# A change to a kernel

A Trainium2 kernel in Tile. Each change is traced through the code before it is run; then its result is given, and at the end why.

## The inputs

From the reference program:

~~~python
kernel_name = 'mk_macaron_d1_jaxref_r4_a65c74'
~~~

The reference program's inputs, by name, type and shape:

~~~text
L0_attn_x: float32 [8, 1024, 256]
L0_attn_gamma_h: float32 [256]
L0_attn_wq_h: float32 [256, 512]
L0_attn_wkv_h: float32 [256, 1024]
L0_attn_wo_h: float32 [512, 256]
L0_attn_ln_g: float32 [256]
L0_attn_ln_b: float32 [256]
L0_attn_wqkv_l: float32 [256, 1536]
L0_attn_wo_l: float32 [512, 256]
L0_attn_rt_q: float32 [256]
L0_attn_rt_kv: float32 [256]
L0_ffn_router_w: float32 [256, 8]
L0_ffn_router_b: float32 [8]
L0_ffn_W1: float32 [8, 256, 128]
L0_ffn_b1: float32 [8, 128]
L0_ffn_W2: float32 [8, 128, 256]
L0_ffn_b2: float32 [8, 256]
~~~

## The kernel

This version passes the check below. Lines that stand in the diff are not repeated here, as marked.

~~~python
# ... lines 1 to 3 stand in the diff
from concourse import mybir
from concourse.bass import ts
from concourse.masks import make_identity
# ... lines 7 to 16 stand in the diff
KD = D // P
E, FE = 8, 128
H, DH, W = 8, 64, 64
INNER = H * DH
KI = INNER // P
NSEL = 256
HALF = 512
NPAD = N + 2 * W
# ... lines 25 to 30 stand in the diff
    tc: tile.TileContext,
    x: bass.AP,
    gamma_h: bass.AP,
    wq_h: bass.AP,
    wkv_h: bass.AP,
    wo_h: bass.AP,
    ln_g: bass.AP,
    ln_b: bass.AP,
    wqkv_l: bass.AP,
    wo_l: bass.AP,
    rt: bass.AP,
    router_w: bass.AP,
    router_b: bass.AP,
    w1: bass.AP,
    b1: bass.AP,
    w2: bass.AP,
    b2: bass.AP,
    out: bass.AP,
# ... lines 49 to 100 stand in the diff
    nc.gpsimd.affine_select(
        out=later,
        in_=later,
        compare_op=ALU.is_gt,
        fill=0.0,
        base=0,
# ... lines 107 to 133 stand in the diff
    def evict(dst, src):
        flip[0] ^= 1
        if flip[0]:
            nc.vector.tensor_copy(dst, src)
        else:
# ... lines 139 to 144 stand in the diff
        ve = two.tile([P, NT], F32, tag="ve", name=f"ve_{n}")
        rstd = two.tile([P, NT], F32, tag="rstd", name=f"rstd_{n}")
        for t in range(NT):
            nc.vector.bn_stats(st[:, t, :], src[:, t, :])
            nc.vector.bn_aggr(mv[:, t, :], st[:, t, :])
        nc.vector.tensor_scalar_add(ve, mv[:, :, 1], EPS)
        nc.gpsimd.tensor_tensor(rstd, ve, mhalf, op=ALU.pow)
        return mv, rstd
    def normalise(dst, src, mv, rstd, t):
# ... lines 154 to 287 stand in the diff
            for j in range(2):
                if mask is not None:
                    nc.tensor.matmul(
                        sim[:, j, :, :], half, mask, start=True, stop=False
                    )
                r = slice(j * DH, (j + 1) * DH)
                for c in range(2):
                    nc.tensor.matmul(
                        sim[:, j, c, :],
                        qT[r, 2 * g + c, q0 : q0 + P],
                        kT[r, 2 * g + c, k0 : k0 + 2 * P],
                        start=(mask is None),
                        stop=(mask is None or c == 1),
                    )
            nmax = three.tile([P, 4], F32, tag="nmax", name=f"nmax_{n}_{g}")
            nc.vector.tensor_reduce(
                nmax.rearrange("p (c j) -> p c j", c=2),
                sim.rearrange("p j c k -> p c j k"),
                axis=AX.X,
                op=ALU.max,
                negate=True,
            )
            a = two.tile([P, 4, 2 * P], F32, tag="a", name=f"a_{n}_{g}")
            asum = three.tile([P, 4], F32, tag="asum", name=f"asum_{n}_{g}")
# ... lines 312 to 318 stand in the diff
                        bias=nmax[:, i : i + 1],
                        accum_out=asum[:, i : i + 1],
                    )
            nc.vector.reciprocal(asum, asum)
            aT = []
            for kc in range(2):
                pa = bank(f"pa_{n}_{g}_{kc}")
                for i in range(4):
                    nc.tensor.transpose(pa[:, ts(i, P)], a[:, i, ts(kc, P)], ident)
                at = two.tile([P, 4, P], F32, tag=f"at{kc}", name=f"at_{n}_{g}_{kc}")
                evict(at.rearrange("p i q -> p (i q)"), pa)
                aT.append(at)
            for i in range(4):
                hh = slice((4 * g + i) * DH, (4 * g + i + 1) * DH)
                for kc in range(2):
                    nc.tensor.matmul(
                        pav[:, hh],
                        aT[kc][:, i, :],
                        v(kc)[:, hh],
                        start=(kc == 0),
                        stop=(kc == 1),
                    )
            quad = slice(4 * g * DH, 4 * (g + 1) * DH)
            nc.vector.tensor_tensor(
                lo[:, quad].rearrange("p (i d) -> p i d", d=DH),
                pav[:, quad].rearrange("p (i d) -> p i d", d=DH),
                asum.unsqueeze(2).to_broadcast([P, 4, DH]),
                op=ALU.mult,
            )
# ... lines 348 to 361 stand in the diff
                    1.0,
                    rt_sb[:, r, :],
                    op0=ALU.mult,
                    op1=ALU.mult,
                    accum_out=sc[:, r, t : t + 1],
                )
        n2 = two.tile([P, NT], F32, tag="n2", name=f"n2_{n}")
        nc.vector.tensor_tensor(n2, mv[:, :, 0], mv[:, :, 0], op=ALU.mult)
        nc.vector.tensor_tensor(n2, n2, mv[:, :, 1], op=ALU.add)
        nc.vector.tensor_scalar(n2, n2, float(D), 1e-24, op0=ALU.mult, op1=ALU.max)
        rn = two.tile([P, NT], F32, tag="rn", name=f"rn_{n}")
        nc.gpsimd.tensor_tensor(rn, n2, mhalf, op=ALU.pow)
        for t in range(NT):
            nc.vector.tensor_scalar_mul(x1[:, t, :], x1[:, t, :], rn[:, t : t + 1])
        rbuf = big.tile([P, BIG], F32, tag="big", name=f"rbuf_{n}")
        for r in range(2):
            for hf in range(2):
                pr = bank(f"pr_{n}_{r}_{hf}")
                for i in range(4):
                    t = 4 * hf + i
                    nc.tensor.matmul(
                        pr[:, ts(i, P)],
                        sc[:, r, t : t + 1].to_broadcast([P, P]),
                        ident,
                        start=True,
                        stop=True,
                    )
                evict(rbuf[:, r * N + hf * HALF : r * N + (hf + 1) * HALF], pr)
        above = two.tile([P, 2, NT], F32, tag="above", name=f"above_{n}")
        tied = two.tile([P, 2, NT], F32, tag="tied", name=f"tied_{n}")
        for r in (1, 0):
            row = rbuf[:, r * N : (r + 1) * N]
            for t in range(NT):
                s = sc[:, r, t : t + 1]
                j1 = two.tile([P, N], BF16, tag="cmp", name=f"cmp1_{n}_{r}_{t}")
                nc.vector.tensor_scalar(
                    j1,
                    row,
                    s,
                    0.0,
                    op0=ALU.is_gt,
                    op1=ALU.add,
                    accum_out=above[:, r, t : t + 1],
                )
                j2 = two.tile([P, N], BF16, tag="cmp", name=f"cmp2_{n}_{r}_{t}")
                nc.vector.scalar_tensor_tensor(
                    j2[:, t * P :],
                    row[:, t * P :],
                    s,
                    later[:, : N - t * P],
                    op0=ALU.is_equal,
                    op1=ALU.mult,
                    accum_out=tied[:, r, t : t + 1],
                )
        rank = two.tile([P, 2, NT], F32, tag="rank", name=f"rank_{n}")
        nc.vector.tensor_tensor(rank, above, tied, op=ALU.add)
        hbuf = big.tile([P, BIG], F32, tag="big", name=f"hbuf_{n}")
        zT = hbuf[:, :1024].rearrange("p (r k c) -> p r k c", r=2, k=KD)
        hqT = hbuf[:, 1024:2048].rearrange("p (c q) -> p c q", c=KI)
        hkT = hbuf[:, 2048:3072].rearrange("p (c q) -> p c q", c=KI)
        hv = hbuf[:, 3072:4096].rearrange("p (c i) -> p c i", c=2)
        hot = {}
        for r in (1, 0):
            hot[r] = rbuf[:, r * 2048 : (r + 1) * 2048].rearrange("p (t j) -> p t j", t=NT)
            for t in range(NT):
                nc.vector.tensor_scalar(
                    hot[r][:, t, :], iota_s, rank[:, r, t : t + 1], None, op0=ALU.is_equal
                )
            for k in range(KD):
                pz = bank(f"pz_{n}_{r}_{k}")
                for t in range(NT):
                    nc.tensor.matmul(
                        pz[:, :NSEL],
                        x1[:, t, ts(k, P)],
                        hot[r][:, t, :],
                        start=(t == 0),
                        stop=(t == NT - 1),
                    )
                nc.vector.tensor_scalar_mul(
                    zT[:, r, k, :], pz[:, :NSEL], gam16[:, k : k + 1]
                )
        hotT = one.tile([P, 2, N], F32, tag="hotT", name=f"hotT_{n}")
        for jc in range(2):
            for hf in range(2):
                pp = bank(f"pp_{n}_{jc}_{hf}")
                for i in range(4):
                    nc.tensor.transpose(
                        pp[:, ts(i, P)], hot[0][:, 4 * hf + i, ts(jc, P)], ident
                    )
                evict(hotT[:, jc, ts(hf, HALF)], pp)
        for c in range(KI):
            pq = bank(f"pq_{n}_{c}")
            for k in range(KD):
                nc.tensor.matmul(
                    pq[:, :NSEL],
                    wq_sb[:, k, ts(c, P)],
                    zT[:, 0, k, :],
                    start=(k == 0),
                    stop=(k == KD - 1),
                )
            nc.scalar.mul(hqT[:, c, :], pq[:, :NSEL], DH**-0.5)
            pk = bank(f"pk_{n}_{c}")
            for k in range(KD):
                nc.tensor.matmul(
                    pk[:, :NSEL],
                    wkv_sb[:, k, ts(c, P)],
                    zT[:, 1, k, :],
                    start=(k == 0),
                    stop=(k == KD - 1),
                )
            nc.vector.tensor_copy(hkT[:, c, :], pk[:, :NSEL])
        for jc in range(2):
            pv = bank(f"pv_{n}_{jc}")
            for k in range(KD):
                nc.tensor.matmul(
                    pv,
                    zT[:, 1, k, ts(jc, P)],
                    wkv_sb[:, k, INNER:],
                    start=(k == 0),
                    stop=(k == KD - 1),
                )
            evict(hv[:, jc, :], pv)
        ho = one.tile([P, 2, D], F32, tag="ho", name=f"ho_{n}")
        for qt in range(2):
            loT = attend(
                hqT, qt * P, hkT, 0, lambda kc: hv[:, kc, :], None, f"{n}h{qt}"
            )
            pho = bank(f"pho_{n}_{qt}")
            for c in range(KI):
                nc.tensor.matmul(
                    pho[:, :D],
                    loT[:, c, :],
                    woh_sb[:, c, :],
                    start=(c == 0),
                    stop=(c == KI - 1),
# ... lines 497 to 509 stand in the diff
        ho, hotT = heavy(x1, mv, n)
        v = big.tile([P, BIG], F32, tag="big", name=f"v_{n}")
        v = v.rearrange("p (s i) -> p s i", i=INNER)
        kT = big.tile([P, BIG], F32, tag="big", name=f"kT_{n}")
        kT = kT.rearrange("p (c m) -> p c m", c=KI)
        qT = big.tile([P, BIG], F32, tag="big", name=f"qT_{n}")
        qT = qT[:, : KI * N].rearrange("p (c m) -> p c m", c=KI)
        for s in range(NT + 1):
            pv = bank(f"lv_{n}_{s}")
            for k in range(KD):
                nc.tensor.matmul(
                    pv,
                    xT[:, k, ts(s, P)],
                    wqkv_sb[:, k, 2 * INNER :],
                    start=(k == 0),
                    stop=(k == KD - 1),
                )
            evict(v[:, s, :], pv)
        KC = NPAD // 3
        for c in range(KI):
            for m in range(3):
                pk = bank(f"lk_{n}_{c}_{m}")
                for k in range(KD):
                    nc.tensor.matmul(
                        pk[:, :KC],
                        wqkv_sb[:, k, INNER + c * P : INNER + (c + 1) * P],
                        xT[:, k, ts(m, KC)],
                        start=(k == 0),
                        stop=(k == KD - 1),
                    )
                evict(kT[:, c, ts(m, KC)], pk[:, :KC])
            for hf in range(2):
                pq = bank(f"lq_{n}_{c}_{hf}")
                for k in range(KD):
                    nc.tensor.matmul(
                        pq,
                        wqkv_sb[:, k, ts(c, P)],
                        xT[:, k, W + hf * HALF : W + (hf + 1) * HALF],
                        start=(k == 0),
# ... lines 549 to 554 stand in the diff
                qT,
                t * P,
# ... lines 557 to 563 stand in the diff
            for c in range(KI):
                nc.tensor.matmul(
                    po[:, :D], loT[:, c, :], wol_sb[:, c, :], start=(c == 0), stop=False
                )
            for jc in range(2):
                nc.tensor.matmul(
                    po[:, :D],
                    hotT[:, jc, ts(t, P)],
                    ho[:, jc, :],
# ... lines 573 to 589 stand in the diff
    from concourse.bass_utils import run_bass_kernel_spmd
    def rows(a):
        a = np.asarray(a)
        return a.reshape(-1, P, a.shape[-1]).transpose(1, 0, 2)
    def column(a):
        return np.asarray(a).reshape(-1, P).T
    at = {k[len("L0_attn_") :]: v for k, v in inputs.items() if k.startswith("L0_attn_")}
    ff = {k[len("L0_ffn_") :]: v for k, v in inputs.items() if k.startswith("L0_ffn_")}
    given = {
        "x": at["x"],
        "gamma_h": column(at["gamma_h"]),
        "wq_h": rows(at["wq_h"]),
        "wkv_h": rows(at["wkv_h"]),
        "wo_h": rows(at["wo_h"]),
        "ln_g": column(at["ln_g"]),
        "ln_b": column(at["ln_b"]),
        "wqkv_l": rows(at["wqkv_l"]),
        "wo_l": rows(at["wo_l"]),
        "rt": np.stack([np.asarray(at["rt_q"]), np.asarray(at["rt_kv"])]),
        "router_w": rows(ff["router_w"]),
        "router_b": ff["router_b"],
        "w1": np.asarray(ff["W1"]).reshape(E, KD, P, FE).transpose(2, 1, 0, 3),
        "b1": np.asarray(ff["b1"]).T,
        "w2": np.asarray(ff["W2"]).transpose(1, 0, 2),
        "b2": ff["b2"],
    }
    nc = bacc.Bacc("TRN2", target_bir_lowering=False, num_devices=1)
    arrays, args = {}, []
    for name, a in given.items():
        a = np.ascontiguousarray(a)
        arrays[f"in_{name}"] = a
        args.append(
            nc.dram_tensor(f"in_{name}", a.shape, mybir.dt.from_np(a.dtype), kind="ExternalInput").ap()
        )
    args.append(nc.dram_tensor("out_x", (B, N, D), F32, kind="ExternalOutput").ap())
    with tile.TileContext(nc) as tc:
        macaron(tc, *args)
    r = run_bass_kernel_spmd(nc, [arrays], core_ids=[0])
    return r.results[0]["out_x"]
~~~

## The check

Each version is built for the chip and then run in the instruction-level simulator with its race detector on. The run must end, and the outputs must be finite and agree with the reference within bounds. A version can fail by a data race, a semaphore race, a deadlock, NaN or inf, wrong values, a read of memory that it has not written, or a refusal by the build. The simulator fills memory that was never written with NaN and refuses most reads of bytes that still belong to an earlier tile. Tile gives a tile its slot at its first write; tiles of one tag take their slots in the order in which the code first writes them, while other ready work may be reordered; a deadlock over slots is found when the kernel is built.

## Change 1, to the kernel above

~~~diff
--- before.py
+++ after.py
@@ -1,3 +1,4 @@
+import math
 from contextlib import ExitStack
 import concourse.bass as bass
 import concourse.tile as tile
@@ -7,10 +8,15 @@
 from concourse._compat import with_exitstack
 F32 = mybir.dt.float32
 BF16 = mybir.dt.bfloat16
+I32 = mybir.dt.int32
 AF = mybir.ActivationFunctionType
 ALU = mybir.AluOpType
 AX = mybir.AxisListType
 PSUM = bass.MemoryType.PSUM
+DRAM = bass.MemoryType.DRAM
+SP = mybir.EngineType.SP
+SYNC = mybir.DependencyInfo(mybir.DependencyClass.Sync, mybir.DependencyReason.DATA)
+ISSUE = mybir.DependencyInfo(mybir.DependencyClass.NoSync, mybir.DependencyReason.DATA)
 P = 128
 B, N, D = 8, 1024, 256
 NT = N // P
@@ -25,6 +31,10 @@
 BIG = 4608
 EPS = 1e-5
 MASKED = -(2.0**100)
+G = 2
+GT = G * NT
+NS = 40
+WROW = KD * FE + D + 1
 @with_exitstack
 def macaron(
     ctx: ExitStack,
@@ -49,52 +59,49 @@
 ):
     nc = tc.nc
     cons = ctx.enter_context(tc.tile_pool(name="cons", bufs=1))
-    hpool = ctx.enter_context(tc.tile_pool(name="h", bufs=2))
+    rows = ctx.enter_context(tc.tile_pool(name="rows", bufs=2))
     big = ctx.enter_context(tc.tile_pool(name="big", bufs=3))
     one = ctx.enter_context(tc.tile_pool(name="one", bufs=1))
     two = ctx.enter_context(tc.tile_pool(name="two", bufs=2))
     three = ctx.enter_context(tc.tile_pool(name="three", bufs=3))
     psim = ctx.enter_context(tc.tile_pool(name="psim", bufs=2, space=PSUM))
     pmm = ctx.enter_context(tc.tile_pool(name="pmm", bufs=4, space=PSUM))
-    def load_h(b):
-        h = hpool.tile([P, NT, D], F32, tag="h", name=f"h{b}")
-        src = x[b].rearrange("(t p) d -> p t d", p=P)
-        for i in range(2):
-            nc.sync.dma_start(out=h[:, ts(i, NT // 2), :], in_=src[:, ts(i, NT // 2), :])
-        return h
-    h_next = load_h(0)
+    dram = ctx.enter_context(tc.tile_pool(name="dram", bufs=1, space=DRAM))
+    slots = ctx.enter_context(tc.tile_pool(name="slots", bufs=3, space=DRAM))
+    h_a = dram.tile([B, N, D], F32, tag="h_a", name="h_a")
+    h_b = dram.tile([B, N, D], F32, tag="h_b", name="h_b")
+    wpk = dram.tile([E, P, WROW], F32, tag="wpk", name="wpk")
+    def by_tile(src, b):
+        return src[b].rearrange("(t p) d -> p t d", p=P)
     def load(src, name):
         t = cons.tile(list(src.shape), F32, tag=name, name=name)
         nc.scalar.dma_start(out=t, in_=src)
         return t
     rw_sb = load(router_w, "rw_sb")
-    b1_sb = load(b1, "b1_sb")
-    b2_sb = load(b2, "b2_sb")
     rb_sb = cons.tile([P, E], F32, tag="rb_sb", name="rb_sb")
     nc.scalar.dma_start(out=rb_sb, in_=router_b.partition_broadcast(P))
-    w1_sb = load(w1, "w1_sb")
-    w2_sb = load(w2, "w2_sb")
-    rt_sb = cons.tile([P, 2, D], F32, tag="rt_sb", name="rt_sb")
-    nc.scalar.dma_start(out=rt_sb, in_=rt.partition_broadcast(P))
-    lng_sb = load(ln_g, "lng_sb")
-    lnb_sb = load(ln_b, "lnb_sb")
-    gam_sb = load(gamma_h, "gam_sb")
-    wq_sb = load(wq_h, "wq_sb")
-    wkv_sb = load(wkv_h, "wkv_sb")
-    woh_sb = load(wo_h, "woh_sb")
-    wqkv_sb = load(wqkv_l, "wqkv_sb")
-    wol_sb = load(wo_l, "wol_sb")
+    wpk_p = wpk.rearrange("e p c -> p e c")
+    for k in range(KD):
+        nc.scalar.dma_start(out=wpk_p[:, :, ts(k, FE)], in_=w1[:, k, :, :])
+    nc.scalar.dma_start(out=wpk_p[:, :, KD * FE : KD * FE + D], in_=w2)
+    with nc.allow_non_contiguous_dma(reason="one bias for each expert and feature"):
+        nc.scalar.dma_start(out=wpk_p[:, :, WROW - 1], in_=b1)
     ident = cons.tile([P, P], F32, tag="ident", name="ident")
     make_identity(nc, ident)
     mhalf = cons.tile([P, NT], F32, tag="mhalf", name="mhalf")
     nc.gpsimd.memset(mhalf, -0.5)
-    iota_s = cons.tile([P, NSEL], F32, tag="iota_s", name="iota_s")
-    nc.gpsimd.iota(
-        iota_s,
-        pattern=[[1, NSEL]],
+    econst = cons.tile([P, GT], F32, tag="econst", name="econst")
+    nc.gpsimd.memset(econst, math.e)
+    lower = cons.tile([P, E, E], F32, tag="lower", name="lower")
+    nc.gpsimd.memset(lower, 1.0)
+    nc.gpsimd.affine_select(
+        out=lower,
+        in_=lower,
+        compare_op=ALU.is_gt,
+        fill=0.0,
         base=0,
+        pattern=[[1, E], [-1, E]],
         channel_multiplier=0,
-        allow_small_or_imprecise_dtypes=True,
     )
     later = cons.tile([P, N], BF16, tag="later", name="later")
     nc.gpsimd.memset(later, 1.0)
@@ -107,27 +114,66 @@
         pattern=[[1, N]],
         channel_multiplier=-1,
     )
-    lower = cons.tile([P, E, E], F32, tag="lower", name="lower")
-    nc.gpsimd.memset(lower, 1.0)
-    nc.gpsimd.affine_select(
-        out=lower,
-        in_=lower,
-        compare_op=ALU.is_gt,
-        fill=0.0,
+    ones = cons.tile([P, P], F32, tag="ones", name="ones")
+    nc.gpsimd.memset(ones, 1.0)
+    ones_b = cons.tile([P, P], BF16, tag="ones_b", name="ones_b")
+    nc.gpsimd.memset(ones_b, 1.0)
+    first = cons.tile([P, NS], F32, tag="first", name="first")
+    nc.gpsimd.iota(
+        first,
+        pattern=[[P, NS]],
         base=0,
-        pattern=[[1, E], [-1, E]],
         channel_multiplier=0,
+        allow_small_or_imprecise_dtypes=True,
+    )
+    b2_sb = cons.tile([96, D], F32, tag="b2_sb", name="b2_sb")
+    nc.vector.memset(b2_sb, 0.0)
+    expert = cons.tile([96, 1], F32, tag="expert", name="expert")
+    nc.gpsimd.memset(expert, -1.0)
+    for i in range(3):
+        nc.scalar.dma_start(out=b2_sb[32 * i : 32 * i + E, :], in_=b2)
+        nc.gpsimd.iota(
+            expert[32 * i : 32 * i + 32, :],
+            pattern=[[0, 1]],
+            base=0,
+            channel_multiplier=1,
+            allow_small_or_imprecise_dtypes=True,
+        )
+    b2_part = cons.tile([96, D], BF16, tag="b2_part", name="b2_part")
+    b2_s = cons.tile([96, D], BF16, tag="b2_s", name="b2_s")
+    nc.vector.tensor_copy(b2_s, b2_sb)
+    for i in range(1, 3):
+        nc.vector.tensor_copy(b2_part, b2_sb)
+        nc.vector.tensor_tensor(b2_sb, b2_sb, b2_part, op=ALU.subtract)
+        nc.vector.tensor_copy(b2_s[32 * i : 32 * i + 32, :], b2_sb[32 * i : 32 * i + 32, :])
+    rt_sb = cons.tile([P, 2, D], F32, tag="rt_sb", name="rt_sb")
+    nc.scalar.dma_start(out=rt_sb, in_=rt.partition_broadcast(P))
+    lng_sb = load(ln_g, "lng_sb")
+    lnb_sb = load(ln_b, "lnb_sb")
+    gam_sb = load(gamma_h, "gam_sb")
+    wq_sb = load(wq_h, "wq_sb")
+    wkv_sb = load(wkv_h, "wkv_sb")
+    woh_sb = load(wo_h, "woh_sb")
+    wqkv_sb = load(wqkv_l, "wqkv_sb")
+    wol_sb = load(wo_l, "wol_sb")
+    iota_s = cons.tile([P, NSEL], F32, tag="iota_s", name="iota_s")
+    nc.gpsimd.iota(
+        iota_s,
+        pattern=[[1, NSEL]],
+        base=0,
+        channel_multiplier=0,
+        allow_small_or_imprecise_dtypes=True,
     )
     half = cons.tile([P, P], BF16, tag="half", name="half")
     nc.gpsimd.memset(half, 0.0)
     nc.gpsimd.memset(half[0:1, 0:W], 1.0)
     nc.gpsimd.memset(half[32:33, W : 2 * W], 1.0)
-    wmask = cons.tile([P, 3, 2, 4 * W], BF16, tag="wmask", name="wmask")
+    wmask = cons.tile([P, 3, 4 * W], BF16, tag="wmask", name="wmask")
     nc.gpsimd.memset(wmask, 0.0)
-    nc.gpsimd.memset(wmask[0:1, :, :, 3 * W :], MASKED)
-    nc.gpsimd.memset(wmask[0:1, 0, :, 0:W], MASKED)
-    nc.gpsimd.memset(wmask[32:33, :, :, 0:W], MASKED)
-    nc.gpsimd.memset(wmask[32:33, 2, :, 3 * W :], MASKED)
+    nc.gpsimd.memset(wmask[0:1, :, 3 * W :], MASKED)
+    nc.gpsimd.memset(wmask[0:1, 0, 0:W], MASKED)
+    nc.gpsimd.memset(wmask[32:33, :, 0:W], MASKED)
+    nc.gpsimd.memset(wmask[32:33, 2, 3 * W :], MASKED)
     gam16 = cons.tile([P, KD], F32, tag="gam16", name="gam16")
     nc.vector.tensor_scalar_mul(gam16, gam_sb, D**0.5)
     flip = [0]
@@ -139,6 +185,13 @@
             nc.scalar.copy(dst, src)
     def bank(name):
         return pmm.tile([P, HALF], F32, tag="mm", name=name)
+    last_of = {AF.Exp: None, AF.Gelu: None}
+    def activate(dst, src, func, **kw):
+        i = nc.scalar.activation(dst, src, func, **kw).ins
+        before = last_of[AF.Gelu if func == AF.Exp else AF.Exp]
+        if before is not None:
+            tc.add_manual_dep(i, before.name, ISSUE, reason="tables take turns")
+        last_of[func] = i
     def stats(src, n):
         st = two.tile([P, NT, 6], F32, tag="st", name=f"st_{n}")
         mv = two.tile([P, NT, 2], F32, tag="mv", name=f"mv_{n}")
@@ -154,134 +207,248 @@
         nc.vector.tensor_scalar(
             dst, src, mv[:, t, 0:1], rstd[:, t : t + 1], op0=ALU.subtract, op1=ALU.mult
         )
-    def normalised_T(src, mv, rstd, n, affine):
+    def logits(y, lg, s, n):
+        mv, rstd = stats(y, n)
+        pl = bank(f"pl_{n}")
+        for hf in range(2):
+            pt = [bank(f"pt_{n}_{hf}_{k}") for k in range(KD)]
+            for i in range(4):
+                t = 4 * hf + i
+                normalise(y[:, t, :], y[:, t, :], mv, rstd, t)
+                for k in range(KD):
+                    nc.tensor.transpose(pt[k][:, ts(i, P)], y[:, t, ts(k, P)], ident)
+            yT = one.tile([P, KD, HALF], F32, tag="yTf", name=f"yTf_{n}_{hf}")
+            for k in range(KD):
+                evict(yT[:, k, :], pt[k])
+            for i in range(4):
+                t = 4 * hf + i
+                for k in range(KD):
+                    nc.tensor.matmul(
+                        pl[:, ts(t, E)],
+                        yT[:, k, ts(i, P)],
+                        rw_sb[:, k, :],
+                        start=(k == 0),
+                        stop=(k == KD - 1),
+                    )
+        nc.vector.tensor_tensor(
+            lg[:, ts(s, NT), :],
+            pl[:, : NT * E].rearrange("p (t e) -> p t e", e=E),
+            rb_sb.unsqueeze(1).to_broadcast([P, NT, E]),
+            op=ALU.add,
+        )
+    def plan(lg, n):
+        rank = one.tile([P, GT, E], F32, tag="erank", name=f"erank_{n}")
+        for s in range(G):
+            ls = lg[:, ts(s, NT), :]
+            mine = ls.unsqueeze(3).to_broadcast([P, NT, E, E])
+            other = ls.unsqueeze(2).to_broadcast([P, NT, E, E])
+            gt = two.tile([P, NT, E, E], F32, tag="cmp", name=f"gt_{n}_{s}")
+            eq = two.tile([P, NT, E, E], F32, tag="cmp", name=f"eq_{n}_{s}")
+            nc.vector.tensor_tensor(gt, other, mine, op=ALU.is_gt)
+            nc.vector.tensor_tensor(eq, other, mine, op=ALU.is_equal)
+            nc.vector.tensor_tensor(
+                eq, eq, lower.unsqueeze(1).to_broadcast([P, NT, E, E]), op=ALU.mult
+            )
+            nc.vector.tensor_tensor(gt, gt, eq, op=ALU.add)
+            nc.vector.tensor_reduce(rank[:, ts(s, NT), :], gt, axis=AX.X, op=ALU.add)
+        chosen = one.tile([P, GT, E], BF16, tag="chosen", name=f"chosen_{n}")
+        nc.vector.tensor_scalar(chosen, rank, 2.0, None, op0=ALU.is_lt)
+        pc = bank(f"pc_{n}")
+        nc.tensor.matmul(
+            pc[:, :P], later[:, :P], chosen.rearrange("p t e -> p (t e)"), start=True, stop=True
+        )
+        nc.tensor.matmul(
+            pc[:, P : 2 * P], ones_b, chosen.rearrange("p t e -> p (t e)"), start=True, stop=True
+        )
+        cnt = one.tile([P, E, GT], F32, tag="cnt", name=f"cnt_{n}")
+        nc.vector.tensor_copy(cnt, pc[:, P : 2 * P].rearrange("p (t e) -> p e t", e=E))
+        upto = one.tile([P, E, GT], F32, tag="upto", name=f"upto_{n}")
+        nc.vector.tensor_tensor_scan(
+            upto.rearrange("p e t -> p (e t)"),
+            ones,
+            cnt.rearrange("p e t -> p (e t)"),
+            0.0,
+            op0=ALU.mult,
+            op1=ALU.add,
+        )
+        tot = one.tile([P, E], F32, tag="tot", name=f"tot_{n}")
+        nc.vector.tensor_reduce(tot, cnt, axis=AX.X, op=ALU.add)
+        pad_i = one.tile([P, E], I32, tag="pad_i", name=f"pad_i_{n}")
+        nc.vector.tensor_scalar_add(pad_i, tot, float(P - 1))
+        nc.vector.tensor_single_scalar(pad_i, pad_i, -P, op=ALU.bitwise_and)
+        pad = one.tile([P, E], F32, tag="pad", name=f"pad_{n}")
+        nc.vector.tensor_copy(pad, pad_i)
+        end = one.tile([P, E], F32, tag="end", name=f"end_{n}")
+        nc.vector.tensor_tensor_scan(end, ones[:, :E], pad, 0.0, op0=ALU.mult, op1=ALU.add)
+        off = one.tile([P, E], F32, tag="off", name=f"off_{n}")
+        nc.vector.tensor_tensor(off, end, pad, op=ALU.subtract)
+        nc.vector.tensor_tensor(off, off, tot, op=ALU.add)
+        nc.vector.tensor_tensor(off, off, upto[:, :, GT - 1], op=ALU.subtract)
+        nc.vector.tensor_tensor(upto, upto, cnt, op=ALU.subtract)
+        nc.vector.tensor_tensor(
+            upto, upto, off.unsqueeze(2).to_broadcast([P, E, GT]), op=ALU.add
+        )
+        slot = one.tile([P, GT, E], F32, tag="slot", name=f"slot_{n}")
+        nc.vector.tensor_tensor(
+            slot,
+            pc[:, :P].rearrange("p (t e) -> p t e", e=E),
+            upto.rearrange("p e t -> p t e"),
+            op=ALU.add,
+        )
+        at, best = [], None
+        for c in range(2):
+            mine = one.tile([P, GT, E], F32, tag="mine", name=f"mine_{n}_{c}")
+            nc.vector.tensor_scalar(mine, rank, float(c), None, op0=ALU.is_equal)
+            took = one.tile([P, GT, E], F32, tag="took", name=f"took_{n}_{c}")
+            nc.vector.tensor_tensor(took, mine, slot, op=ALU.mult)
+            at_f = one.tile([P, GT], F32, tag="at_f", name=f"at_f_{n}_{c}")
+            nc.vector.tensor_reduce(at_f, took, axis=AX.X, op=ALU.add)
+            at_i = three.tile([P, GT], I32, tag=f"at{c}_i", name=f"at{c}_i_{n}")
+            nc.vector.tensor_copy(at_i, at_f)
+            at.append(at_i)
+            nc.vector.tensor_tensor(took, mine, lg, op=ALU.mult)
+            l = one.tile([P, GT], F32, tag=f"best{c}", name=f"best{c}_{n}")
+            nc.vector.tensor_reduce(l, took, axis=AX.X, op=ALU.add)
+            best = l if c == 0 else (best, l)
+        e = one.tile([P, GT], F32, tag="gexp", name=f"gexp_{n}")
+        nc.vector.tensor_tensor(e, best[1], best[0], op=ALU.subtract)
+        ex = one.tile([P, GT], F32, tag="gex", name=f"gex_{n}")
+        nc.gpsimd.tensor_tensor(ex, econst, e, op=ALU.pow)
+        gate = [
+            three.tile([P, GT], F32, tag=f"gate{c}", name=f"gate{c}_{n}") for c in range(2)
+        ]
+        nc.vector.tensor_scalar(e, ex, 1.0, 2.0, op0=ALU.add, op1=ALU.mult)
+        nc.vector.reciprocal(gate[0], e)
+        nc.vector.tensor_tensor(gate[1], gate[0], ex, op=ALU.mult)
+        cmp = two.tile([P, NS, E], F32, tag="cmp", name=f"ends_{n}")
+        nc.vector.tensor_tensor(
+            cmp,
+            end.unsqueeze(1).to_broadcast([P, NS, E]),
+            first.unsqueeze(2).to_broadcast([P, NS, E]),
+            op=ALU.is_le,
+        )
+        te = one.tile([P, NS], F32, tag="te", name=f"te_{n}")
+        nc.vector.tensor_reduce(te, cmp, axis=AX.X, op=ALU.add)
+        nc.vector.tensor_scalar_min(te, te, float(E - 1))
+        te_i = two.tile([1, NS], I32, tag="te_i", name=f"te_i_{n}")
+        nc.vector.tensor_copy(te_i, te[0:1, :])
+        sel = two.tile([96, NS], BF16, tag="sel", name=f"sel_{n}")
+        nc.vector.tensor_scalar(sel, te[:96, :], expert, None, op0=ALU.is_equal)
+        return at, gate, te_i, sel
+    def route(ys, lg, n):
+        at, gate, te_i, sel = plan(lg, n)
+        xs = slots.tile([NS * P, D], F32, tag="xs", name=f"xs_{n}")
+        sent = []
+        for t in range(GT):
+            for c in range(2):
+                i = nc.gpsimd.indirect_dma_start(
+                    xs,
+                    bass.IndirectOffsetOnAxis(ap=at[c][:, t : t + 1], axis=0),
+                    ys[t // NT][:, t % NT, :],
+                    None,
+                    bounds_check=NS * P - 1,
+                ).ins
+                if sent:
+                    tc.declare_no_dep(i, group=f"sent_{n}", reason="no two tokens share a slot")
+                tc.add_to_no_dep_group(f"sent_{n}", i)
+                sent.append(i)
+        return at, gate, te_i, sel, xs, sent
+    def experts(routed, n):
+        _, _, te_i, sel, xs, sent = routed
+        ys = slots.tile([NS * P, D], F32, tag="ys", name=f"ys_{n}")
+        for j in range(NS // 2):
+            m = f"{n}_{j}"
+            xp = three.tile([P, 2, D], F32, tag="xp", name=f"xp_{m}")
+            rows = slice(2 * j * P, 2 * (j + 1) * P)
+            i = nc.sync.dma_start(out=xp, in_=xs[rows, :].rearrange("(i p) d -> p i d", p=P)).ins
+            for s in sent:
+                tc.add_manual_dep(i, s.name, SYNC, reason="all rows are in their slots")
+            wt = two.tile([P, 2, WROW], F32, tag="wt", name=f"wt_{m}")
+            for i in range(2):
+                v = nc.values_load(
+                    te_i[0:1, 2 * j + i : 2 * j + i + 1], engines=[SP], min_val=0, max_val=E - 1
+                )
+                nc.sync.dma_start(
+                    out=wt[:, i, :],
+                    in_=wpk[bass.ds(v, 1), :, :].rearrange("e p c -> (e p) c"),
+                )
+            pt = bank(f"pt_{m}")
+            for i in range(2):
+                for k in range(KD):
+                    nc.tensor.transpose(pt[:, ts(2 * i + k, P)], xp[:, i, ts(k, P)], ident)
+            xT = two.tile([P, 2, KD, P], F32, tag="xT", name=f"xT_{m}")
+            evict(xT.rearrange("p i k c -> p (i k c)"), pt)
+            ph = bank(f"ph_{m}")
+            act = two.tile([P, 2, P], F32, tag="act", name=f"act_{m}")
+            for i in range(2):
+                for k in range(KD):
+                    nc.tensor.matmul(
+                        ph[:, ts(i, P)],
+                        wt[:, i, ts(k, FE)],
+                        xT[:, i, k, :],
+                        start=(k == 0),
+                        stop=(k == KD - 1),
+                    )
+                activate(
+                    act[:, i, :], ph[:, ts(i, P)], AF.Gelu, bias=wt[:, i, WROW - 1 : WROW]
+                )
+            po = bank(f"po_{m}")
+            for i in range(2):
+                nc.tensor.matmul(
+                    po[:, ts(i, D)],
+                    sel[:, 2 * j + i : 2 * j + i + 1].to_broadcast([96, P]),
+                    b2_s,
+                    start=True,
+                    stop=False,
+                )
+                nc.tensor.matmul(
+                    po[:, ts(i, D)],
+                    act[:, i, :],
+                    wt[:, i, KD * FE : KD * FE + D],
+                    start=False,
+                    stop=True,
+                )
+            yp = two.tile([P, 2, D], F32, tag="yp", name=f"yp_{m}")
+            evict(yp.rearrange("p i d -> p (i d)"), po)
+            nc.sync.dma_start(out=ys[rows, :].rearrange("(i p) d -> p i d", p=P), in_=yp)
+        return ys
+    def combine(dst, routed, ys, s, t, n):
+        at, gate = routed[:2]
+        for c in range(2):
+            col = slice(s * NT + t, s * NT + t + 1)
+            got = two.tile([P, D], F32, tag=f"got{c}", name=f"got{c}_{n}_{t}")
+            nc.gpsimd.indirect_dma_start(
+                got,
+                None,
+                ys,
+                bass.IndirectOffsetOnAxis(ap=at[c][:, col], axis=0),
+                bounds_check=NS * P - 1,
+            )
+            nc.vector.scalar_tensor_tensor(
+                dst, got, gate[c][:, col], dst, op0=ALU.mult, op1=ALU.add
+            )
+    def normalised_T(src, mv, rstd, n):
         yT = one.tile([P, KD, NPAD], F32, tag="yT", name=f"yT_{n}")
         for hf in range(2):
             pt = [bank(f"pt_{n}_{hf}_{k}") for k in range(KD)]
             for i in range(4):
                 t = 4 * hf + i
-                y = three.tile([P, D], F32, tag="y", name=f"y_{n}_{t}")
+                y = two.tile([P, D], F32, tag="junk", name=f"y_{n}_{t}")
                 normalise(y, src[:, t, :], mv, rstd, t)
                 for k in range(KD):
                     nc.tensor.transpose(pt[k][:, ts(i, P)], y[:, ts(k, P)], ident)
             for k in range(KD):
-                dst = yT[:, k, W + hf * HALF : W + (hf + 1) * HALF]
-                if affine:
-                    nc.vector.tensor_scalar(
-                        dst,
-                        pt[k],
-                        lng_sb[:, k : k + 1],
-                        lnb_sb[:, k : k + 1],
-                        op0=ALU.mult,
-                        op1=ALU.add,
-                    )
-                else:
-                    evict(dst, pt[k])
+                nc.vector.tensor_scalar(
+                    yT[:, k, W + hf * HALF : W + (hf + 1) * HALF],
+                    pt[k],
+                    lng_sb[:, k : k + 1],
+                    lnb_sb[:, k : k + 1],
+                    op0=ALU.mult,
+                    op1=ALU.add,
+                )
         return yT
-    def gates(yT, n):
-        pl = bank(f"pl_{n}")
-        for t in range(NT):
-            for k in range(KD):
-                nc.tensor.matmul(
-                    pl[:, ts(t, E)],
-                    yT[:, k, W + t * P : W + (t + 1) * P],
-                    rw_sb[:, k, :],
-                    start=(k == 0),
-                    stop=(k == KD - 1),
-                )
-        lg = one.tile([P, NT, E], F32, tag="lg", name=f"lg_{n}")
-        nc.vector.tensor_tensor(
-            lg,
-            pl[:, : NT * E].rearrange("p (t e) -> p t e", e=E),
-            rb_sb.unsqueeze(1).to_broadcast([P, NT, E]),
-            op=ALU.add,
-        )
-        mine = lg.unsqueeze(3).to_broadcast([P, NT, E, E])
-        other = lg.unsqueeze(2).to_broadcast([P, NT, E, E])
-        gt = two.tile([P, NT, E, E], F32, tag="cmp", name=f"gt_{n}")
-        eq = two.tile([P, NT, E, E], F32, tag="cmp", name=f"eq_{n}")
-        nc.vector.tensor_tensor(gt, other, mine, op=ALU.is_gt)
-        nc.vector.tensor_tensor(eq, other, mine, op=ALU.is_equal)
-        nc.vector.tensor_tensor(
-            eq, eq, lower.unsqueeze(1).to_broadcast([P, NT, E, E]), op=ALU.mult
-        )
-        nc.vector.tensor_tensor(gt, gt, eq, op=ALU.add)
-        rank = one.tile([P, NT, E], F32, tag="erank", name=f"erank_{n}")
-        nc.vector.tensor_reduce(rank, gt, axis=AX.X, op=ALU.add)
-        top = one.tile([P, NT], F32, tag="top", name=f"top_{n}")
-        nc.vector.tensor_reduce(top, lg, axis=AX.X, op=ALU.max)
-        ex = one.tile([P, NT, E], F32, tag="ex", name=f"ex_{n}")
-        nc.vector.tensor_tensor(
-            ex, lg, top.unsqueeze(2).to_broadcast([P, NT, E]), op=ALU.subtract
-        )
-        nc.scalar.activation(ex, ex, AF.Exp)
-        nc.vector.scalar_tensor_tensor(
-            ex, rank, 2.0, ex, op0=ALU.is_lt, op1=ALU.mult
-        )
-        tot = one.tile([P, NT], F32, tag="tot", name=f"tot_{n}")
-        nc.vector.tensor_reduce(tot, ex, axis=AX.X, op=ALU.add)
-        nc.vector.reciprocal(tot, tot)
-        g = one.tile([P, NT, E], F32, tag="g", name=f"g_{n}")
-        nc.vector.tensor_tensor(
-            g, ex, tot.unsqueeze(2).to_broadcast([P, NT, E]), op=ALU.mult
-        )
-        return g
-    def ffn(h, n):
-        mv, rstd = stats(h, n)
-        yT = normalised_T(h, mv, rstd, n, False)
-        g = gates(yT, n)
-        gTs, rows = [], []
-        for hf in range(2):
-            pg = bank(f"pg_{n}_{hf}")
-            for i in range(4):
-                nc.tensor.matmul(
-                    pg[:E, ts(i, P)], g[:, 4 * hf + i, :], ident, start=True, stop=True
-                )
-            gT = two.tile([E, HALF], F32, tag="gT", name=f"gT_{n}_{hf}")
-            evict(gT, pg[:E, :])
-            row = two.tile([P, 2, HALF], F32, tag="row", name=f"row_{n}_{hf}")
-            for e in range(E):
-                c = 32 * (e % 4)
-                nc.sync.dma_start(out=row[c : c + 1, e // 4, :], in_=gT[e : e + 1, :])
-            gTs.append(gT)
-            rows.append(row)
-        for hf in range(2):
-            act = big.tile([P, BIG], F32, tag="big", name=f"act_{n}_{hf}")
-            act = act[:, : E * HALF].rearrange("p (e c) -> p e c", e=E)
-            for e in range(E):
-                gb = three.tile([P, HALF], F32, tag="gb", name=f"gb_{n}_{hf}_{e}")
-                c = 32 * (e % 4)
-                nc.gpsimd.partition_broadcast(gb, rows[hf][c : c + 1, e // 4, :])
-                ph = bank(f"ph_{n}_{hf}_{e}")
-                for k in range(KD):
-                    nc.tensor.matmul(
-                        ph,
-                        w1_sb[:, k, e, :],
-                        yT[:, k, W + hf * HALF : W + (hf + 1) * HALF],
-                        start=(k == 0),
-                        stop=(k == KD - 1),
-                    )
-                nc.scalar.activation(act[:, e, :], ph, AF.Gelu, bias=b1_sb[:, e : e + 1])
-                nc.vector.tensor_tensor(act[:, e, :], act[:, e, :], gb, op=ALU.mult)
-            for i in range(4):
-                t = 4 * hf + i
-                po = bank(f"po_{n}_{t}")
-                nc.tensor.matmul(
-                    po[:, :D], gTs[hf][:, ts(i, P)], b2_sb, start=True, stop=False
-                )
-                for e in range(E):
-                    nc.tensor.matmul(
-                        po[:, :D],
-                        act[:, e, ts(i, P)],
-                        w2_sb[:, e, :],
-                        start=False,
-                        stop=(e == E - 1),
-                    )
-                nc.vector.scalar_tensor_tensor(
-                    h[:, t, :], po[:, :D], 0.5, h[:, t, :], op0=ALU.mult, op1=ALU.add
-                )
     def attend(qT, q0, kT, k0, v, mask, n):
-        lo = two.tile([P, INNER], F32, tag="lo", name=f"lo_{n}")
+        lo = one.tile([P, INNER], F32, tag="lo", name=f"lo_{n}")
         pav = bank(f"pav_{n}")
         for g in range(2):
             sim = psim.tile([P, 2, 2, 2 * P], F32, tag="sim", name=f"sim_{n}_{g}")
@@ -312,7 +479,7 @@
             for c in range(2):
                 for j in range(2):
                     i = 2 * c + j
-                    nc.scalar.activation(
+                    activate(
                         a[:, i, :],
                         sim[:, j, c, :],
                         AF.Exp,
@@ -348,14 +515,14 @@
         plt = bank(f"plt_{n}")
         for c in range(KI):
             nc.tensor.transpose(plt[:, ts(c, P)], lo[:, ts(c, P)], ident)
-        loT = two.tile([P, KI, P], F32, tag="loT", name=f"loT_{n}")
+        loT = one.tile([P, KI, P], F32, tag="loT", name=f"loT_{n}")
         evict(loT.rearrange("p c q -> p (c q)"), plt)
         return loT
     def heavy(x1, mv, n):
         sc = two.tile([P, 2, NT], F32, tag="sc", name=f"sc_{n}")
         for t in range(NT):
             for r in range(2):
-                junk = three.tile([P, D], F32, tag="y", name=f"junk_{n}_{t}_{r}")
+                junk = two.tile([P, D], F32, tag="junk", name=f"junk_{n}_{t}_{r}")
                 nc.vector.scalar_tensor_tensor(
                     junk,
                     x1[:, t, :],
@@ -497,13 +664,18 @@
                 )
             evict(ho[:, qt, :], pho[:, :D])
         return ho, hotT
-    def attention(h, n):
-        mv, rstd = stats(h, f"{n}a")
+    def attention(routed, ys, s, b):
+        n = f"{b}at"
         x1 = one.tile([P, NT, D], F32, tag="x1", name=f"x1_{n}")
+        nc.sync.dma_start(out=x1, in_=by_tile(x, b))
         for t in range(NT):
-            normalise(x1[:, t, :], h[:, t, :], mv, rstd, t)
+            combine(x1[:, t, :], routed, ys, s, t, n)
+        nc.sync.dma_start(out=by_tile(h_a, b), in_=x1)
+        mv, rstd = stats(x1, f"{n}a")
+        for t in range(NT):
+            normalise(x1[:, t, :], x1[:, t, :], mv, rstd, t)
         mv, rstd = stats(x1, f"{n}b")
-        xT = normalised_T(x1, mv, rstd, f"{n}b", True)
+        xT = normalised_T(x1, mv, rstd, f"{n}b")
         for k in range(KD):
             nc.gpsimd.memset(xT[:, k, :W], 0.0)
             nc.gpsimd.memset(xT[:, k, W + N :], 0.0)
@@ -549,6 +721,7 @@
                         stop=(k == KD - 1),
                     )
                 nc.scalar.mul(qT[:, c, ts(hf, HALF)], pq, DH**-0.5)
+        y = rows.tile([P, NT, D], F32, tag="rows", name=f"rows_{n}")
         for t in range(NT):
             kind = 0 if t == 0 else 2 if t == NT - 1 else 1
             loT = attend(
@@ -557,7 +730,7 @@
                 kT,
                 t * P,
                 lambda kc: v[:, t + kc, :],
-                wmask[:, kind, :, :],
+                wmask[:, kind].unsqueeze(1).to_broadcast([P, 2, 4 * W]),
                 f"{n}l{t}",
             )
             po = bank(f"lo_{n}_{t}")
@@ -573,17 +746,51 @@
                     start=False,
                     stop=(jc == 1),
                 )
-            nc.vector.tensor_tensor(h[:, t, :], po[:, :D], h[:, t, :], op=ALU.add)
-    for b in range(B):
-        h = h_next
-        if b + 1 < B:
-            h_next = load_h(b + 1)
-        ffn(h, f"{b}f0")
-        attention(h, f"{b}at")
-        ffn(h, f"{b}f1")
-        dst = out[b].rearrange("(t p) d -> p t d", p=P)
-        for i in range(2):
-            nc.sync.dma_start(out=dst[:, ts(i, NT // 2), :], in_=h[:, ts(i, NT // 2), :])
+            ha = two.tile([P, D], F32, tag="ha", name=f"ha_{n}_{t}")
+            nc.sync.dma_start(out=ha, in_=by_tile(h_a, b)[:, t, :])
+            nc.vector.tensor_tensor(y[:, t, :], po[:, :D], ha, op=ALU.add)
+        nc.sync.dma_start(out=by_tile(h_b, b), in_=y)
+        return y
+    def first_rows(b):
+        y = rows.tile([P, NT, D], F32, tag="rows", name=f"rows_{b}")
+        nc.sync.dma_start(out=y, in_=by_tile(x, b))
+        return y
+    def last(routed, ys, s, b):
+        for t in range(NT):
+            o = two.tile([P, D], F32, tag="ha", name=f"o_{b}_{t}")
+            nc.sync.dma_start(out=o, in_=by_tile(h_b, b)[:, t, :])
+            combine(o, routed, ys, s, t, f"{b}o")
+            nc.sync.dma_start(out=by_tile(out, b)[:, t, :], in_=o)
+    first_routed, first_out, last_routed = {}, {}, {}
+    def R0(g):
+        lg = one.tile([P, GT, E], F32, tag="lg", name=f"lg_{g}a")
+        ys = [first_rows(g * G + s) for s in range(G)]
+        for s in range(G):
+            logits(ys[s], lg, s, f"{g * G + s}f0")
+        first_routed[g] = route(ys, lg, f"{g}f0")
+    def E0(g):
+        first_out[g] = experts(first_routed[g], f"{g}f0")
+    def A(g):
+        lg = one.tile([P, GT, E], F32, tag="lg", name=f"lg_{g}b")
+        ys = []
+        for s in range(G):
+            ys.append(attention(first_routed[g], first_out[g], s, g * G + s))
+            logits(ys[s], lg, s, f"{g * G + s}f1")
+        last_routed[g] = route(ys, lg, f"{g}f1")
+    def E1(g):
+        ys = experts(last_routed[g], f"{g}f1")
+        for s in range(G):
+            last(last_routed[g], ys, s, g * G + s)
+    NG = B // G
+    R0(0)
+    E0(0)
+    for g in range(NG):
+        if g + 1 < NG:
+            R0(g + 1)
+        A(g)
+        if g + 1 < NG:
+            E0(g + 1)
+        E1(g)
 def kernel(**inputs):
     import numpy as np
     import concourse.bacc as bacc
~~~

### Trace

1. Hunks in order.
 - Imports and constants: `G = 2`, `GT = 16`, `NS = 40`, `WROW = 513`.
 - Pools: `h` is replaced by `rows` (2 × 8 KiB). New DRAM pools are `dram` (`h_a`, `h_b`, `wpk`) and `slots` with bufs=3 (tags `xs`, `ys`).
 - Constants: `w1`, `w2`, `b1` are packed into `wpk`. New tiles are `econst`, `ones`, `ones_b`, `first`, `expert`, `b2_part` and the three-part bias `b2_s`. `wmask` loses a dimension.
 - `activate`: NoSync edges between Exp and Gelu.
 - `logits`, `plan`, `route`, `experts`, `combine` replace `gates` and `ffn`.
 - `normalised_T` is always affine; `lo` and `loT` move to bufs=1; `junk` moves to `two`.
 - `attention` now combines, stores `h_a`, and returns `y`. `R0/E0/A/E1` replace the batch loop.

2. Does `wpk` receive every byte under the right index? `w1` is [128, 2, 8, 128], so `w1[:, k, :, :]` is [128, 8, 128], matching `wpk_p[:, :, ts(k, FE)]`. `w2` [128, 8, 256] fills columns 256 to 511 and `b1` [128, 8] fills column 512. All 513 columns are written, and `wt[:, i, WROW - 1 : WROW]` reads the bias.

3. Is the bias split right? `expert` becomes 0..31 in each of three 32-row groups. `b2_sb` is zeroed before 8 rows per group are loaded. `b2_s` holds the rounded value in rows 0–31, the first residual in 32–63 and the second in 64–95. `sel` is one-hot at e, 32+e and 64+e, so the K=96 matmul sums the three parts. Starts 0, 32 and 64 agree between input and output.

4. Slot arithmetic in `plan`. `later[p, j]` is 1 where j > p, so `pc[:, :P]` counts earlier partitions. `chosen` spans 16 × 8 = 128 columns; both matmuls lie in one 2 KiB bank with start and stop set, and neither accumulates later. `off` becomes start_e plus tot_e minus the inclusive count at t=15, that is start_e minus everything before expert e. Adding exclusive `upto` and `pc` gives unique slots. The addition takes one PSUM input only, as the Trainium skill's PSUM rules require on VectorE.

5. Is 40 tiles enough? Two thousand and forty-eight tokens with two choices give 4096 rows. Padding adds at most 8 × 127 = 1016, for 5112 and so at most 39 full tiles. `first` ends at 39 × 128 = 4992; `te` is clamped to 7. No index exceeds 5119.

6. Gates: `e` is best1 − best0 and `ex` is e to that power. gate0 = 1/(2(1+ex)) and gate1 = gate0·ex, which carries the old factor 0.5. These values agree with the removed softmax over the top two.

7. SBUF bytes per partition. `cons` is about 43,780 with small tiles rounded to 32; `rows` 16,384; `big` 55,296; `one` 40,320; `two` 2 × 24,480 = 48,960; `three` 3 × 2,368 = 7,104. The sum is about 211,840, against about 208 KiB usable. It fits by about 1 KiB. PSUM: `psim` 2 × 2 banks plus `pmm` 4 banks is 8.

8. Can slots deadlock? In `logits` the first writes in tag `mm` are two `pt`, then `pl`, then two `pt`; the earlier pair is released after `evict`, so four slots serve. `xs` is first written in the order R0(0), R0(1), A(0), R0(2). `te_i`/`sel` with two slots: A(0) needs R0(0)'s, last read in E0(0). `at*_i` with three: R0(2) needs R0(0)'s, last read in A(0). Every release precedes the demand in code order. The `activate` edges point only backward.

9. Are the scatters ordered with the readers? Each `indirect_dma_start` in a group touches unique rows, by step 4. Every `xp` load gets SYNC edges from all 32 × 2 / 2 instructions.

10. Correction to the count: 16 tiles times 2 choices is 32 scatters, and `for s in sent` names all of them. The DMA page states that completion semaphores, not queues, order DMAs; the SYNC class supplies that wait. The internals of `declare_no_dep` are not printed.

11. Who writes every row of `xs` before it is read? The only writer is the scatter in `route`: 32 DMAs × 128 rows = 4096 distinct rows. The tile holds `NS * P` = 5120 rows. No memset or DMA fills the remaining 1024.

12. `experts` runs `range(NS // 2)`, 20 trips, and loads `xs[rows, :]` with 256 rows each. The trips cover rows 0–255, a middle 2560–2815, and the last 4864–5119. All 5120 rows are read whatever the counts. With at most 39 used tiles, tile 39 on trip 19 is never written on any routing; padding inside earlier experts also appears. For `xs_0f0` those bytes are never written and so are NaN in the simulator.

13. Is that NaN contained? `nc.tensor.transpose(pt[...], xp[...], ident)`: the skill's TensorE page describes transpose as a matmul mode, `out = in.T @ identity`. If computed as products, one NaN row times zeros spoils the whole 128-column block, and real tokens of a partly filled tile too. If purely moved, NaN stays in padding columns: `xT`, `ph`, Gelu and `po` rows carry it, and `ys` padding rows are never gathered. In either case NaN passes through PSUM, ScalarE and `yp`. No line masks it.

14. Remaining places: `h_a` and `h_b` are fully written before their per-tile reads. The `wmask` broadcast gives [P, 2, 256], one bank of `sim`. `values_load` reads `te_i`, written in `plan`.

15. Weighing. Layout, arithmetic, space and slots close. The one certain fault is the read of at least 1024 unwritten `xs` rows in E0(0), met on every schedule. It can show as an unwritten read at the DMA, but since the simulator fills such memory with NaN, the likelier face is NaN at the transposes and Gelu. A pass remains possible only if transposes move data and padding NaN is tolerated. The forecast is NaN on the way.

Verdict before the run: it produces NaN or inf (chance of passing: 30 in 100).

### Result

The version produced NaN or inf.

~~~text
NonfiniteError: xs_0f0_400 has 17664 nan elements, 26.953125%
~~~

## Trying a fix

Steps 11 and 12 found it: `xs_0f0` is read with padding slots unwritten. The 17664 NaN elements at 26.953125% mean 69 of 256 rows in one `xp` load. Every new `xs` needs defined rows before its scatters; zeroing in `route` serves all slots without adding SBUF.

~~~diff
--- before.py
+++ after.py
@@ -339,4 +339,10 @@
         at, gate, te_i, sel = plan(lg, n)
         xs = slots.tile([NS * P, D], F32, tag="xs", name=f"xs_{n}")
+        zero = two.tile([P, D], F32, tag="junk", name=f"zero_{n}")
+        nc.vector.memset(zero, 0.0)
+        cleared = nc.sync.dma_start(
+            out=xs.rearrange("(j p) d -> p j d", p=P),
+            in_=zero.unsqueeze(1).to_broadcast([P, NS, D]),
+        ).ins
         sent = []
         for t in range(GT):
@@ -349,4 +355,5 @@
                     bounds_check=NS * P - 1,
                 ).ins
+                tc.add_manual_dep(i, cleared.name, SYNC, reason="all slots are zero")
                 if sent:
                     tc.declare_no_dep(i, group=f"sent_{n}", reason="no two tokens share a slot")
~~~

All 5120 rows become finite before the 32 scatters overwrite 4096 of them. Each scatter waits for the clearing DMA, and each load already waits for every scatter, so padding is ordered too. The zero tile uses a `junk` slot of the same 1024 bytes, adding no space. Remaining risks are the builder's acceptance of the broadcast SBUF source, the interaction of manual edges with the exemption group, and a hidden fault in later routing. Chance of passing: 77 in 100.

The patched version passed the check.

The patched version passed, so clearing each `xs` closes the read in the simulator; it was not run on a chip. The patch cures the fault. Each of the eight `route` calls clears 5120 rows, and its 32 scatters wait for that. Buffers allocated and cleared once would be another place to mend. The edges to `cleared` were not tested apart from the clearing, so their need is not proven.

## Why change 1 failed

The deciding rule comes from the setting of the check: memory that was never written holds NaN. Before the change, `ffn` worked on all the tokens without scattering them into a buffer padded per expert. It read only the columns of `yT` that hold real tokens, not the `W` columns at each edge.

For a chip the matter is open. Finite leftovers are harmless, but the Trainium skill describes a TensorE transpose as `out = in.T @ identity`; whether a leftover NaN would spread to real tokens there is not settled (not run).

The trace in hindsight. The forecast of NaN was right. Steps 11 and 12 decided it, and both recount correctly.

Step 15's "the likelier face is NaN at the transposes and Gelu" is false: the message names `xs_0f0`, the source of the load. Tile 39, step 12's leading example, is not the reported read, since the last trip would show at least 128 unwritten rows; the step also names padding inside earlier experts, which fits.

Step 10 marks that the insides of `declare_no_dep` are not printed. The results do not settle step 13's two cases of transpose: the first run reported the load, and the patched version has no NaN in the padding. They agree with step 8: a deadlock over slots is found when the kernel is built, and both versions reached the simulator.

To carry over. When rows are scattered into a padded buffer that is then loaded whole, compare the rows written with the rows loaded, and look for the line that fills the padding before the first load.
